# A change to a kernel

A Trainium2 kernel in raw Bass. Each change is traced through the code before it is run; then its result is given, and at the end why.

## The inputs

From the reference program:

~~~python
kernel_name = 'mk_perceiver_d1_seqx_r4_20a85d'
~~~

The reference program's inputs, by name, type and shape:

~~~text
x: float32 [8, 64, 256]
ctx_768: float32 [8, 1601, 192]
mask_BxS2_bk0: bool [8, 1601]
L0_xattn_ln_x_g: float32 [192]
L0_xattn_ln_x_b: float32 [192]
L0_xattn_ln_l_g: float32 [256]
L0_xattn_ln_l_b: float32 [256]
L0_xattn_qn_g: float32 [64]
L0_xattn_kn_g: float32 [64]
L0_xattn_Wq: float32 [256, 256]
L0_xattn_Wkv: float32 [512, 192]
L0_xattn_Wlkv: float32 [512, 256]
L0_xattn_Wo: float32 [256, 256]
L0_xattn_bo: float32 [256]
L0_attn_mu0: float32 [256]
L0_attn_W_x0: float32 [160, 256]
L0_attn_W_x2: float32 [256, 160]
L0_attn_x_bias: float32 [5, 256]
L0_attn_W_r: float32 [128, 256]
L0_attn_W_w1: float32 [64, 256]
L0_attn_W_w2: float32 [128, 64]
L0_attn_b_w2: float32 [128]
L0_attn_W_k: float32 [128, 256]
L0_attn_W_v: float32 [256, 256]
L0_attn_W_g: float32 [256, 256]
L0_attn_bonus: float32 [4, 32]
L0_attn_gn_weight: float32 [256]
L0_attn_gn_bias: float32 [256]
L0_attn_W_o: float32 [256, 256]
L0_ffn_gate_w: float32 [16, 256]
L0_ffn_e_bias: float32 [16]
L0_ffn_gate_proj: float32 [16, 128, 256]
L0_ffn_up_proj: float32 [16, 128, 256]
L0_ffn_down_proj: float32 [16, 256, 128]
L0_ffn_shared_gate_w: float32 [128, 256]
L0_ffn_shared_up_w: float32 [128, 256]
L0_ffn_shared_down_w: float32 [256, 128]
~~~

## The kernel

This version passes the check below. Parts that the changes do not touch are left out, as marked.

~~~python
from contextlib import ExitStack
import numpy as np
import concourse.bass as bass
from concourse import mybir
F32 = mybir.dt.float32
BF16 = mybir.dt.bfloat16
U8 = mybir.dt.uint8
I32 = mybir.dt.int32
ALU = mybir.AluOpType
ACT = mybir.ActivationFunctionType
AX = mybir.AxisListType
P = 128
B, T, D = 8, 64, 256
S, DC = 1601, 192
H, DH = 4, 64
NT = B * T // P
HALF = DC // 2
W = HALF + 1
FULL = S // P
TAIL = S - FULL * P
NG = (FULL + 1) // 2 + 1
KEYS = S + T
NPAIR = H // 2
CH = 512
NCH = -(-KEYS // CH)
STEPS = NPAIR * NCH
NE, INTER, TOPK, TOPG, NGRP = 16, 128, 4, 2, 4
LEVELS = 6
LN_EPS = 1e-5
MASKED = -1e30
ARENA = 33600
NXH = 3
def constants():
    i = np.arange(P)
    same = i[:, None] // T == i[None, :] // T
    u, pos = i[:, None], i[None, :]
    sums = np.zeros((P, LEVELS, P), np.float32)
    pick = np.zeros((P, LEVELS, T), np.int32)
    for lv in range(LEVELS):
        m = 1 << lv
        right = (pos // m) % 2 == 1
        sums[:, lv] = same & (u // m == pos // m) & np.where(right, u < pos, u > pos)
        s, t = (i % T)[:, None], np.arange(T)[None, :]
        pick[:, lv] = (s // (2 * m) == t // (2 * m)) & ((s // m) % 2 == 0) & ((t // m) % 2 == 1)
    e = np.arange(NE)
    return {
        "c_ident": np.eye(P, dtype=np.float32),
        "c_sums": sums,
        "c_pick": pick,
        "c_head": (i[:, None] // 32 == np.arange(4)[None, :]).astype(np.float32),
        "c_row": (np.arange(B)[:, None, None] == np.arange(B)[None, :, None]).astype(np.float32) * np.ones((B, B, P), np.float32),
        "c_before": (e[None, :] < e[:, None]).astype(np.float32).reshape(1, NE * NE),
        "c_gbefore": (np.arange(4)[None, :] < np.arange(4)[:, None]).astype(np.float32).reshape(1, 16),
    }
def build(nc, a, out):
    x_dram = a["x"].rearrange("b t d -> (b t) d").rearrange("(i p) d -> p i d", p=P)
    out_dram = out.rearrange("b t d -> (b t) d").rearrange("(i p) d -> p i d", p=P)
    with ExitStack() as ctx:
        def sb(name, shape, dt=F32):
            return ctx.enter_context(nc.sbuf_tensor(name, shape, dt))
        def sem(name):
            return ctx.enter_context(nc.semaphore(name))
        ps = [ctx.enter_context(nc.psum_tensor(f"bank{i}", [P, 512], F32)) for i in range(8)]
        score_bank, k_bank, tx_bank, tp_bank, y_bank = ps[0:4], ps[4], ps[5], ps[6], ps[7]
        arena = sb("arena", [P, ARENA])
        def carve(at, *shapes):
            views = []
            for shape in shapes:
                n = int(np.prod(shape[1:]))
                v = arena[0:shape[0], at:at + n]
                if len(shape) == 3:
                    v = v.rearrange("p (a b) -> p a b", a=shape[1])
                if len(shape) == 4:
                    v = v.rearrange("p (a b c) -> p a b c", a=shape[1], b=shape[2])
                views.append(v)
                at += n
            assert at <= ARENA, at
            return (*views, at)
        ident = sb("ident", [P, P])
        sums = sb("sums", [P, LEVELS, P])
# ... lines 81 to 83 left out
        before = sb("before", [P, NE * NE])
# ... lines 85 to 97 left out
        bo = sb("bo", [1, D])
        wx0 = sb("wx0", [P, 2, 160])
        wx2a = sb("wx2a", [P, D])
        wx2b = sb("wx2b", [32, D])
        wr = sb("wr", [P, 2, 128])
        wk = sb("wk", [P, 2, 128])
        ww1 = sb("ww1", [P, 2, 64])
        ww2 = sb("ww2", [65, 128])
        wv = sb("wv", [P, 2, D])
        wg = sb("wg", [P, 2, D])
        wo2 = sb("wo2", [P, 2, D])
        gnw = sb("gnw", [P, D])
        gnb = sb("gnb", [P, D])
        gatew = sb("gatew", [P, 2, NE])
        ebias = sb("ebias", [P, NE])
        mask_bias = sb("mask_bias", [B, KEYS], BF16)
        X = sb("X", [P, NT, D])
        big = sb("big", [P, NT, D])
        st = sb("st", [P, NT, 6])
        mv = sb("mv", [P, NT, 2])
        rs = sb("rs", [P, NT])
        xT = sb("xT", [P, 2, B * T])
        qkss = sb("qkss", [P, 2 * NT * H])
        qkr = sb("qkr", [P, 2 * NT * H])
        oT = sb("oT", [P, NPAIR, B * T])
        *cx, at = carve(0, *[(P, FULL + 1, DC)] * 2)
        *xh, at = carve(at, *[(P, FULL + 1, 2 * W)] * NXH)
        at_kT1 = at + NPAIR * S
        *kT, at = carve(at, *[(P, NPAIR, S)] * 2)
        *pr, at = carve(at, *[(P, KEYS)] * 2)
        *pT, at = carve(at, *[(P, 4, P)] * 2)
        *xhT, at = carve(at, *[(W, 2, 256)] * 2)
        *kn, at = carve(at, *[(P, 512)] * 2)
        xn, wkv_raw, rowsel_f, _ = carve(at_kT1, (P, NT, D), (HALF, 2, 2 * D), (B, B, P))
        mask_in, _ = carve(at_kT1 - NPAIR * S, (B, S))
        mask_in = mask_in.bitcast(I32)
        ksq, qk, qb, klT, vlat, at = carve(at, (P, 512), (P, 2, NT, D), (P, B * NPAIR, P), (P, NPAIR, B * T), (T, B, D))
        cst = sb("cst", [P, 2, 2, 6])
        cmv = sb("cmv", [P, 2, 2, 2])
        crs = sb("crs", [P, 2, 2])
        kss = sb("kss", [P, 2, 8])
        kr = sb("kr", [P, 2, 8])
        mx = sb("mx", [P, 2, NCH])
        nm = sb("nm", [P, 2])
        ls = sb("ls", [P, 2, NCH])
        lsum = sb("lsum", [P, 2])
        rl = sb("rl", [P, 2])
        plat = sb("plat", [P, T])
        plT = sb("plT", [T, P])
        ysb = sb("ysb", [P, 2 * W])
        yT = sb("yT", [W, 2, P])
        eg, eu, ed, at = carve(0, (P, NE + 1, 2 * INTER), (P, NE + 1, 2 * INTER), (P, NE + 1, D))
        eg = eg.rearrange("p e (c i) -> p e c i", c=2)
        eu = eu.rearrange("p e (c i) -> p e c i", c=2)
        *mixed, at_mixed = carve(at, *[(P, 2, B * T)] * 5)
        sil0, sil1, inter0, inter1, at_pw = carve(at, *[(P, B * T)] * 4)
        sil, inter = [sil0, sil1], [inter0, inter1]
        pw, _ = carve(at_pw, (P, 2, NT * NE * NE))
        pw = [pw[:, k].rearrange("p (i a b) -> p i a b", i=NT, a=NE) for k in range(2)]
        *tmix, at = carve(at_mixed, *[(P, B * T)] * 2)
        delta, xpa, rT, rkT, ew, vn, sg, ex, ruk, aT, on, acc, at = carve(
            at, (P, 2, B * T), (P, B * T), (P, B * T), (P, B * T), (P, NT, 128), (P, NT, D), (P, NT, D), (P, LEVELS, B * T),
            (P, B * T), (P, NT, H * T), (P, NT, D), (P, NT, D))
        aT = aT.rearrange("p i (h t) -> p i h t", h=H)
        xpb = sb("xpb", [32, B * T])
        wt = sb("wt", [65, B * T])
        dcoef = sb("dcoef", [P, NT, 4])
        hs = sb("hs", [P, 4, NT * H])
        fe = sb("fe", [P, 12, NT, NE])
        fg = sb("fg", [P, 8, NT, NGRP])
        gw = sb("gw", [P, 3, NT, 16])
        x_in = sem("x_in"); setup_in = sem("setup_in"); mixer_in = sem("mixer_in"); expert_in = sem("expert_in")
        ctx_in = [sem(f"ctx_in{i}") for i in range(2)]
        stored = sem("stored")
        pool_const = sem("pool_const"); mask_ready = sem("mask_ready")
        ln_stats = sem("ln_stats"); ln_aggr = sem("ln_aggr"); ln_rstd = sem("ln_rstd"); ln_out = sem("ln_out")
        tok_T = sem("tok_T"); tok_T_evac = sem("tok_T_evac")
        wkv_bias = sem("wkv_bias"); wkv_ready = sem("wkv_ready")
        lat_mm = sem("lat_mm"); lat_evac = sem("lat_evac")
        vlat_mm = sem("vlat_mm"); vlat_evac = sem("vlat_evac")
        lat_sq = sem("lat_sq"); lat_ss = sem("lat_ss"); lat_r = sem("lat_r"); lat_n = sem("lat_n")
        lat_nT = sem("lat_nT"); lat_nT_evac = sem("lat_nT_evac");
        cstat = sem("cstat"); caggr = sem("caggr"); crstd = sem("crstd"); xh_ready = sem("xh_ready")
        xhT_mm = sem("xhT_mm"); xhT_evac = sem("xhT_evac")
        k_mm = sem("k_mm"); k_sq = sem("k_sq"); k_ss = sem("k_ss"); k_r = sem("k_r"); k_n = sem("k_n")
        kT_mm = sem("kT_mm"); kT_evac = sem("kT_evac")
        score_mm = sem("score_mm"); chunk_max = sem("chunk_max"); row_max = sem("row_max")
        exp_done = sem("exp_done"); row_sum = sem("row_sum"); row_inv = sem("row_inv"); plat_ready = sem("plat_ready")
        pT_mm = sem("pT_mm"); pT_evac = sem("pT_evac"); y_mm = sem("y_mm"); y_evac = sem("y_evac")
        yT_mm = sem("yT_mm"); yT_evac = sem("yT_evac"); o_mm = sem("o_mm"); o_evac = sem("o_evac")
        res_mm = sem("res_mm"); res_add = sem("res_add")
        d_ready = sem("d_ready"); xx_ready = sem("xx_ready"); xp_mm = sem("xp_mm"); xp_act = sem("xp_act")
        mu_mm = sem("mu_mm"); mu_use = sem("mu_use"); mixed_ready = sem("mixed_ready")
        r_mm = sem("r_mm"); r_evac = sem("r_evac"); kk_mm = sem("kk_mm"); kk_evac = sem("kk_evac")
        w1_mm = sem("w1_mm"); w1_act = sem("w1_act"); w2_mm = sem("w2_mm"); w2_act = sem("w2_act")
        v_mm = sem("v_mm"); v_evac = sem("v_evac"); g_mm = sem("g_mm"); g_act = sem("g_act")
        e_mm = sem("e_mm"); e_act = sem("e_act"); ruk_ready = sem("ruk_ready"); dc_mm = sem("dc_mm")
        level_ready = sem("level_ready"); a_zero = sem("a_zero"); a_mm = sem("a_mm"); a_pick = sem("a_pick")
        av_mm = sem("av_mm"); vec = sem("vec"); o_cent = sem("o_cent"); o_sq = sem("o_sq")
        gn_var = sem("gn_var"); gn_r = sem("gn_r"); o_gated = sem("o_gated"); oT2_mm = sem("oT2_mm"); oT2_evac = sem("oT2_evac")
        gate_mm = sem("gate_mm"); gate_exp = sem("gate_exp"); comb_ready = sem("comb_ready")
        gu_mm = sem("gu_mm"); silu = sem("silu"); inter_ready = sem("inter_ready"); down_mm = sem("down_mm"); acc_done = sem("acc_done")
        pool_tick = sem("pool_tick"); vec_tick = sem("vec_tick")
        def rows(t):
            return P if t < FULL else TAIL
        def tiles(g):
            return [2 * g, 2 * g + 1] if 2 * g + 1 < FULL else [2 * g]
        groups = B * NG
        chunks = B * STEPS
        steps = (B + 1) * (STEPS) + STEPS + 0
        def group_of(u):
            b, k = divmod(u, STEPS)
            return b * NG + k if b < B and k < NG else None
        def chunk_of(u):
            m = u - STEPS
            return m if 0 <= m < chunks else None
        def lag(u, n):
            return chunk_of(u - n) if u >= n else None
        def span(c):
            return c * CH, min(KEYS, (c + 1) * CH)
        def key_tiles(c):
            return [(t, t * P, t * P + rows(t)) for t in range(4 * c, min(4 * c + 4, FULL + 1))]
        block = ctx.enter_context(nc.Block())
        def kn_sq(i):
            return pr[i // 2][:, (i % 2) * 512:(i % 2 + 1) * 512]
# ... lines 223 to 274 left out
        SETUP = 8 * 16
        MIXER = 22 * 16
        EXPERT = 6 * 16
        @block.gpsimd
        def _(pool):
            tick = [0]
            def then(ins):
                tick[0] += 1
                ins.then_inc(pool_tick, 1)
                pool.wait_ge(pool_tick, tick[0])
# ... lines 285 to 293 left out
            def rstd(n):
                pool.wait_ge(ln_aggr, n + 1)
                then(pool.tensor_scalar(rs[:], mv[:, :, 1], LN_EPS, None, ALU.add))
                pool.tensor_tensor(rs[:], rs[:], neg_half[:, 0:NT], ALU.pow).then_inc(ln_rstd, 1)
            def group_rstd(n):
                pool.wait_ge(caggr, n + 1)
                k, r = len(tiles(n % NG)), rows(tiles(n % NG)[0])
                then(pool.tensor_scalar(crs[0:r, n % 2, 0:k], cmv[0:r, n % 2, 0:k, 1], LN_EPS, None, ALU.add))
                pool.tensor_tensor(crs[0:r, n % 2, 0:k], crs[0:r, n % 2, 0:k], neg_half[0:r, 0:k], ALU.pow).then_inc(crstd, 1)
# ... lines 303 to 310 left out
            pool.wait_ge(lat_ss, 2 * NT)
            then(pool.tensor_scalar(qkr[:], qkss[:], 1.0 / DH, 1e-16, ALU.mult, ALU.max))
            pool.tensor_tensor(qkr[:], qkr[:], neg_half[:, 0:2 * NT * H], ALU.pow).then_inc(lat_r, 1)
            for u in range(steps):
                n = group_of(u)
                if n is None:
                    continue
                if n + 2 < groups:
                    group_rstd(n + 2)
                pool.wait_ge(k_ss, n + 1)
                k, r = 4 * len(tiles(n % NG)), rows(tiles(n % NG)[0])
                then(pool.tensor_scalar(kr[0:r, n % 2, 0:k], kss[0:r, n % 2, 0:k], 1.0 / DH, 1e-16, ALU.mult, ALU.max))
                pool.tensor_tensor(kr[0:r, n % 2, 0:k], kr[0:r, n % 2, 0:k], neg_half[0:r, 0:k], ALU.pow).then_inc(k_r, 1)
            rstd(2)
            pool.wait_ge(gn_var, 1)
            then(pool.tensor_scalar(hs[:, 2, :], hs[:, 1, :], 1.0 / DH, LN_EPS, ALU.mult, ALU.add))
            pool.tensor_tensor(hs[:, 2, :], hs[:, 2, :], neg_half[:, 0:NT * H], ALU.pow).then_inc(gn_r, 1)
            rstd(3)
        @block.tensor
        def _(pe):
            def mm(out_, l, r, start=True, stop=True):
                return nc.tensor.matmul(out_, l, r, start=start, stop=stop)
            pe.wait_ge(setup_in, SETUP)
            for c in range(2):
                last = mm(ps[6][0:1, :], lnx_b[:, c:c + 1], wkv_raw[:, c, :], c == 0, c == 1)
            last.then_inc(wkv_bias, 1)
            pe.wait_ge(ln_out, 2 * NT)
            for i in range(NT):
                for c in range(2):
                    last = nc.tensor.transpose(ps[c][:, i * P:(i + 1) * P], big[:, i, c * P:(c + 1) * P], ident[:])
            last.then_inc(tok_T, 1)
            pe.wait_ge(tok_T_evac, 2)
            for i in range(NT):
                for c in range(2):
                    mm(ps[2 + i][:, 0:D], xT[:, c, i * P:(i + 1) * P], wq[:, c, :], c == 0, c == 1)
                for c in range(2):
                    last = mm(ps[2 + i][:, D:2 * D], xT[:, c, i * P:(i + 1) * P], wlkv[:, c, 0:D], c == 0, c == 1)
                last.then_inc(lat_mm, 1)
            for b in range(B):
                bank = ps[(0, 1, 6, 7)[b // 2]]
                if b // 2 == 2:
                    pe.wait_ge(wkv_ready, 1)
                for c in range(2):
                    last = mm(bank[0:T, (b % 2) * D:(b % 2 + 1) * D], xT[:, c, b * T:(b + 1) * T], wlkv[:, c, D:2 * D], c == 0, c == 1)
                last.then_inc(vlat_mm, 1)
            pe.wait_ge(lat_n, 2)
            pe.wait_ge(lat_ss, 2 * NT)
            for j in range(2):
                for pair in range(NPAIR):
                    for i in range(NT):
                        last = nc.tensor.transpose(ps[2 + 2 * j + pair][:, i * P:(i + 1) * P], qk[:, j, i, pair * P:(pair + 1) * P], ident[:])
                    last.then_inc(lat_nT, 1)
            pe.wait_ge(lat_nT_evac, 1)
            pe.wait_ge(vlat_evac, 4)
            pe.wait_ge(wkv_ready, 1)
            pe.wait_ge(mask_ready, 2)
            def turn_context(n):
                b, g = divmod(n, NG)
                pe.wait_ge(xh_ready, n + 1)
                if n >= 2:
                    pe.wait_ge(kT_evac, n - 1)
                for i, t in enumerate(tiles(g)):
                    for c in range(2):
                        last = nc.tensor.transpose(tx_bank[0:W, c * 256 + i * P:c * 256 + i * P + rows(t)],
                                                   xh[b % NXH][0:rows(t), t, c * W:(c + 1) * W], ident[0:rows(t), 0:rows(t)])
                last.then_inc(xhT_mm, 1)
            def keys(n):
                g = n % NG
                pe.wait_ge(xhT_evac, n + 1)
                if n >= 1:
                    pe.wait_ge(k_n, n)
                for i, t in enumerate(tiles(g)):
                    for c in range(2):
                        k = W - c
                        last = mm(k_bank[0:rows(t), i * D:(i + 1) * D], xhT[n % 2][0:k, c, i * P:i * P + rows(t)], wkv[0:k, c, 0:D], c == 0, c == 1)
                last.then_inc(k_mm, 1)
            def turn_keys(n):
                g = n % NG
                pe.wait_ge(k_n, n + 1)
                if n + 1 < groups:
                    pe.wait_ge(xhT_evac, n + 2)
                for i, t in enumerate(tiles(g)):
                    for pair in range(NPAIR):
                        last = nc.tensor.transpose(tx_bank[:, pair * 256 + i * P:pair * 256 + i * P + rows(t)],
                                                   kn[n % 2][0:rows(t), i * D + pair * P:i * D + (pair + 1) * P], ident[0:rows(t), 0:rows(t)])
                last.then_inc(kT_mm, 1)
            def scores(m):
                b, k = divmod(m, STEPS)
                pair, c = divmod(k, NCH)
                lo, hi = span(c)
                if m >= NCH:
                    pe.wait_ge(exp_done, m - NCH + 1)
                pe.wait_ge(kT_evac, b * NG + min(2 * c + 2, NG))
                bank = score_bank[c][:, 0:hi - lo]
                mm(bank, rowsel[:, b, :], mask_bias[:, lo:hi], True, False)
                q = qb[:, b * NPAIR + pair, :]
                if hi <= S:
                    last = mm(bank, q, kT[b % 2][:, pair, lo:hi], False, True)
                else:
                    mm(bank[:, 0:S - lo], q, kT[b % 2][:, pair, lo:S], False, False)
                    last = mm(bank[:, S - lo:hi - lo], q, klT[:, pair, b * T:(b + 1) * T], False, True)
                last.then_inc(score_mm, 1)
            def turn_probs(m):
                c = m % NCH
                j = m // NCH
                pe.wait_ge(exp_done, m + 1)
                if m >= 1:
                    pe.wait_ge(pT_evac, m)
                for i, (t, lo, hi) in enumerate(key_tiles(c)):
                    last = nc.tensor.transpose(tp_bank[0:hi - lo, i * P:(i + 1) * P], pr[j % 2][:, lo:hi], ident[:])
                if c == NCH - 1:
                    pe.wait_ge(plat_ready, j + 1)
                    last = nc.tensor.transpose(tp_bank[0:T, P:2 * P], plat[:], ident[:])
                last.then_inc(pT_mm, 1)
            def context_sum(m):
                b = m // STEPS
                c = m % NCH
                j = m // NCH
                pe.wait_ge(pT_evac, m + 1)
                if c == 0 and j >= 1:
                    pe.wait_ge(y_evac, j)
                for i, (t, lo, hi) in enumerate(key_tiles(c)):
                    last = mm(y_bank[:, 0:2 * W - 1], pT[m % 2][0:hi - lo, i, :], xh[b % NXH][0:hi - lo, t, 0:2 * W - 1], t == 0, t == FULL)
                if c == NCH - 1:
                    last.then_inc(y_mm, 1)
            def turn_sum(j):
                pe.wait_ge(y_evac, j + 1)
                pe.wait_ge(pT_evac, NCH * (j + 1) + (1 if NCH * (j + 1) < chunks else 0))
                nc.tensor.transpose(tp_bank[0:W, 0:P], ysb[:, 0:W], ident[:])
                nc.tensor.transpose(tp_bank[0:HALF, P:2 * P], ysb[:, W:2 * W - 1], ident[:]).then_inc(yT_mm, 1)
            def head_out(j):
                b, pair = divmod(j, NPAIR)
                pe.wait_ge(yT_evac, 2 * (j + 1))
                if NCH * (j + 1) + 1 < chunks:
                    pe.wait_ge(pT_evac, NCH * (j + 1) + 2)
                bank = tp_bank[:, 0:P]
                cols = slice(D + pair * P, D + (pair + 1) * P)
                mm(bank, wkv[0:W, 0, cols], yT[0:W, 0, :], True, False)
                mm(bank, wkv[0:HALF, 1, cols], yT[0:HALF, 1, :], False, False)
                mm(bank, vlat[:, b, pair * P:(pair + 1) * P], plT[:], False, True).then_inc(o_mm, 1)
            turn_context(0)
            for u in range(steps):
                n, m = group_of(u), chunk_of(u)
                prev = group_of(u - 1) if u else None
                if prev is not None:
                    turn_keys(prev)
                if n is not None:
                    keys(n)
                    if n + 1 < groups:
                        turn_context(n + 1)
                m6, m7 = lag(u, 6), lag(u, 7)
                if m6 is not None and m6 % NCH == NCH - 1:
                    turn_sum(m6 // NCH)
                if m7 is not None and m7 % NCH == NCH - 1:
                    head_out(m7 // NCH)
                if m is not None:
                    scores(m)
                if m6 is not None and m6 % NCH == NCH - 1:
                    pe.wait_ge(yT_evac, 2 * (m6 // NCH + 1))
                if m7 is not None and m7 % NCH == NCH - 1:
                    pe.wait_ge(o_evac, 2 * (m7 // NCH + 1))
                if lag(u, 4) is not None:
                    turn_probs(lag(u, 4))
                if lag(u, 5) is not None:
                    context_sum(lag(u, 5))
            pe.wait_ge(o_evac, 2 * NPAIR * B)
            pe.wait_ge(mixer_in, MIXER)
            for i in range(NT):
                for c in range(NPAIR):
                    mm(ps[i][:, 0:D], oT[:, c, i * P:(i + 1) * P], wo[:, c, :], c == 0, False)
                mm(ps[i][:, 0:D], ones_row[:], bo[:], False, True).then_inc(res_mm, 1)
            def turn_tokens(n, src):
                pe.wait_ge(ln_out, NT * n)
                for i in range(NT):
                    for c in range(2):
                        last = nc.tensor.transpose(ps[4 + c][:, i * P:(i + 1) * P], src[:, i, c * P:(c + 1) * P], ident[:])
                last.then_inc(tok_T, 1)
# ... lines 488 to 495 left out
            def rates(i):
                for c in range(2):
                    s = 2 * i + c
                    if s >= 4:
                        pe.wait_ge(mu_use, s - 3)
                    if i < 4:
                        l, r = wx2a[32 * i:32 * i + 32, c * P:(c + 1) * P], xpa[32 * i:32 * i + 32, :]
                    else:
                        l, r = wx2b[:, c * P:(c + 1) * P], xpb[:]
                    nc.tensor.matmul(ps[s % 4][:], l, r, start=True, stop=True, tile_position=(32 * (i % 4), 0)).then_inc(mu_mm, 1)
# ... lines 506 to 596 left out
            def down(e):
                pe.wait_ge(inter_ready, e + 1)
                for i in range(NT):
                    if e >= 2 and i % 2 == 0:
                        pe.wait_ge(acc_done, (e - 2) * NT + i + 2)
                    last = mm(ps[4 + 2 * (e % 2) + i // 2][:, (i % 2) * D:(i % 2 + 1) * D], inter[e % 2][:, i * P:(i + 1) * P], ed[:, e, :])
                    if i % 2:
                        last.then_inc(down_mm, 1)
# ... lines 605 to 614 left out
        @block.scalar
        def _(act):
            A = nc.scalar.activation
            act.wait_ge(setup_in, SETUP)
            act.wait_ge(tok_T, 1)
            for c in range(2):
                A(xT[:, c, :], ps[c][:], ACT.Identity, bias=lnl_b[:, c:c + 1], scale=lnl_g[:, c:c + 1]).then_inc(tok_T_evac, 1)
            for i in range(NT):
                act.wait_ge(lat_mm, i + 1)
                A(kn_sq(i), ps[2 + i][:], ACT.Square).then_inc(lat_sq, 1)
            for j in range(4):
                act.wait_ge(vlat_mm, 2 * j + 2)
                A(vlat[:, 2 * j:2 * j + 2, :], ps[(0, 1, 6, 7)[j]][0:T, :], ACT.Copy).then_inc(vlat_evac, 1)
            act.wait_ge(lat_nT, 4)
            act.wait_ge(pool_const, 1)
            act.wait_ge(lat_r, 1)
            for pair in range(NPAIR):
                for h in range(2):
                    part = slice(h * DH, (h + 1) * DH)
                    A(qb[part, pair::NPAIR, h * T:(h + 1) * T], ps[2 + pair][part, :].rearrange("p (b t) -> p b t", b=B), ACT.Copy,
                      scale=qkg[part, 0:1])
                last = A(klT[:, pair, :], ps[4 + pair][:], ACT.Copy)
            last.then_inc(lat_nT_evac, 1)
            def evac_context(n):
                act.wait_ge(xhT_mm, n + 1)
                k = 256 if n % NG < NG - 1 else TAIL
                A(xhT[n % 2][:, :, 0:k], tx_bank[0:W, :].rearrange("p (c k) -> p c k", c=2)[:, :, 0:k], ACT.Copy).then_inc(xhT_evac, 1)
            def square_keys(n):
                act.wait_ge(k_mm, n + 1)
                if n >= 1:
                    act.wait_ge(k_ss, n)
                r, k = rows(tiles(n % NG)[0]), D * len(tiles(n % NG))
                A(ksq[0:r, 0:k], k_bank[0:r, 0:k], ACT.Square).then_inc(k_sq, 1)
            def evac_keys(n):
                b, g = divmod(n, NG)
                act.wait_ge(kT_mm, n + 1)
                k = 256 if g < NG - 1 else TAIL
                A(kT[b % 2][:, :, 256 * g:256 * g + k], tx_bank[:].rearrange("p (c k) -> p c k", c=2)[:, :, 0:k], ACT.Copy).then_inc(kT_evac, 1)
            def exponentials(m):
                j, c = divmod(m, NCH)
                act.wait_ge(row_max, j + 1)
                lo, hi = span(c)
                A(pr[j % 2][:, lo:hi], score_bank[c][:, 0:hi - lo], ACT.Exp, bias=nm[:, j % 2:j % 2 + 1], accum_out=ls[:, j % 2, c:c + 1]).then_inc(exp_done, 1)
            evac_context(0)
            for u in range(steps):
                n = group_of(u)
                prev = group_of(u - 1) if u else None
                if prev is not None:
                    evac_keys(prev)
                m4 = lag(u, 4)
                if m4 is not None and m4 % NCH < NCH - 1:
                    exponentials(m4)
                    if m4 % NCH == NCH - 2:
                        exponentials(m4 + 1)
                if n is not None:
                    square_keys(n)
                    if n + 1 < groups:
                        evac_context(n + 1)
                m6, m7 = lag(u, 6), lag(u, 7)
                if m6 is not None and m6 % NCH == NCH - 1:
                    j = m6 // NCH
                    act.wait_ge(yT_mm, j + 1)
                    A(yT[:, 0, :], tp_bank[0:W, 0:P], ACT.Copy).then_inc(yT_evac, 1)
                    A(yT[0:HALF, 1, :], tp_bank[0:HALF, P:2 * P], ACT.Copy).then_inc(yT_evac, 1)
                if m7 is not None and m7 % NCH == NCH - 1:
                    j = m7 // NCH
                    b, pair = divmod(j, NPAIR)
                    act.wait_ge(o_mm, j + 1)
                    for h in range(2):
                        part = slice(h * DH, (h + 1) * DH)
                        A(oT[part, pair, b * T:(b + 1) * T], tp_bank[part, h * T:(h + 1) * T], ACT.Copy).then_inc(o_evac, 1)
            act.wait_ge(mixer_in, MIXER)
            act.wait_ge(tok_T, 2)
            for c in range(2):
                A(xT[:, c, :], ps[4 + c][:], ACT.Copy).then_inc(tok_T_evac, 1)
            act.wait_ge(xp_mm, 1)
            A(xpa[:], ps[6][:], ACT.Tanh).then_inc(xp_act, 1)
            A(xpb[:], ps[7][0:32, :], ACT.Tanh).then_inc(xp_act, 1)
            act.wait_ge(r_mm, 1)
            A(rT[:], ps[4][:], ACT.Copy).then_inc(r_evac, 1)
            act.wait_ge(w1_mm, 1)
            A(wt[0:64, :], ps[5][0:64, :], ACT.Tanh).then_inc(w1_act, 1)
            act.wait_ge(kk_mm, 1)
            A(rkT[:], ps[6][:], ACT.Copy).then_inc(kk_evac, 1)
            act.wait_ge(w2_mm, 1)
            A(ew[:], ps[7][:], ACT.Exp).then_inc(w2_act, 1)
            for j in range(2):
                act.wait_ge(v_mm, j + 1)
                A(vn[:, 2 * j:2 * j + 2, :], ps[j][:], ACT.Copy).then_inc(v_evac, 1)
            for s in range(2 * NT):
                i, half = divmod(s, 2)
# ... lines 706 to 713 left out
            for c in range(2):
                A(delta[:, c, :], ps[c][:], ACT.Copy).then_inc(oT2_evac, 1)
            act.wait_ge(tok_T, 3)
            for c in range(2):
                A(xT[:, c, :], ps[4 + c][:], ACT.Copy).then_inc(tok_T_evac, 1)
            act.wait_ge(gate_mm, 1)
            A(fe[:, 0], ps[6][:, 0:NT * NE], ACT.Exp, scale=-1.0).then_inc(gate_exp, 1)
# ... lines 721 to 726 left out
        def _(dve):
            V = nc.vector
            tick = [0]
            def then(ins):
                tick[0] += 1
                ins.then_inc(vec_tick, 1)
                dve.wait_ge(vec_tick, tick[0])
            def norm_tokens(n, src, dst):
                for i in range(NT):
                    V.bn_stats(st[:, i, :], src[:, i, :]).then_inc(ln_stats, 1)
                dve.wait_ge(ln_stats, NT * (n + 1))
                for i in range(NT):
                    last = V.bn_aggr(mv[:, i, :], st[:, i, :])
                last.then_inc(ln_aggr, 1)
                dve.wait_ge(ln_rstd, n + 1)
                for i in range(NT):
                    V.tensor_scalar(dst[:, i, :], src[:, i, :], mv[:, i, 0:1], rs[:, i:i + 1], ALU.subtract, ALU.mult).then_inc(ln_out, 1)
# ... lines 744 to 748 left out
            for c in range(2):
                V.tensor_scalar(wkv[0:HALF, c, :], wkv_raw[:, c, :], lnx_g[:, c:c + 1], None, ALU.mult)
            V.scalar_tensor_tensor(qkg[:], qg[:], DH ** -0.5, kg[:], ALU.mult, ALU.mult)
            dve.wait_ge(wkv_bias, 1)
            V.tensor_copy(wkv[HALF:W, 0, :], ps[6][0:1, :]).then_inc(wkv_ready, 1)
            def group_stats(n):
                b, g = divmod(n, NG)
                if g == 0:
                    dve.wait_ge(ctx_in[b % 2], 32 * (b // 2 + 1))
                for i, t in enumerate(tiles(g)):
                    last = V.bn_stats(cst[0:rows(t), n % 2, i, :], cx[b % 2][0:rows(t), t, :])
                last.then_inc(cstat, 1)
                dve.wait_ge(cstat, n + 1)
                for i, t in enumerate(tiles(g)):
                    last = V.bn_aggr(cmv[0:rows(t), n % 2, i, :], cst[0:rows(t), n % 2, i, :])
                last.then_inc(caggr, 1)
            def normalise(n):
                b, g = divmod(n, NG)
                dve.wait_ge(crstd, n + 1)
                for i, t in enumerate(tiles(g)):
                    r = rows(t)
                    last = V.tensor_scalar(xh[b % NXH][0:r, t, :].rearrange("p (c w) -> p c w", c=2)[:, :, 0:HALF],
                                           cx[b % 2][0:r, t, :].rearrange("p (c w) -> p c w", c=2),
                                           cmv[0:r, n % 2, i, 0:1], crs[0:r, n % 2, i:i + 1], ALU.subtract, ALU.mult)
                last.then_inc(xh_ready, 1)
            dve.wait_ge(pool_const, 1)
            group_stats(0)
            group_stats(1)
            for i in range(NT):
                dve.wait_ge(lat_sq, i + 1)
                sq = kn_sq(i).rearrange("p (j h d) -> p j h d", j=2, h=H)
                for j in range(2):
                    V.tensor_reduce(qkss[:, (j * NT + i) * H:(j * NT + i + 1) * H], sq[:, j], AX.X, ALU.add).then_inc(lat_ss, 1)
            normalise(0)
            normalise(1)
            dve.wait_ge(lat_r, 1)
            for i in range(NT):
                for j in range(2):
                    last = V.tensor_tensor(qk[:, j, i, :].rearrange("p (h d) -> p h d", h=H), ps[2 + i][:, j * D:(j + 1) * D].rearrange("p (h d) -> p h d", h=H),
                                           qkr[:, (j * NT + i) * H:(j * NT + i + 1) * H].unsqueeze(2).broadcast_to([P, H, DH]), ALU.mult)
                    if i == NT - 1:
                        last.then_inc(lat_n, 1)
            def key_sums(n):
                dve.wait_ge(k_sq, n + 1)
                r, k = rows(tiles(n % NG)[0]), len(tiles(n % NG))
                V.tensor_reduce(kss[0:r, n % 2, 0:4 * k], ksq[0:r, 0:D * k].rearrange("p (h d) -> p h d", d=DH), AX.X, ALU.add).then_inc(k_ss, 1)
            def scale_keys(n):
                dve.wait_ge(k_r, n + 1)
                r, k = rows(tiles(n % NG)[0]), len(tiles(n % NG))
                V.tensor_tensor(kn[n % 2][0:r, 0:D * k].rearrange("p (h d) -> p h d", d=DH), k_bank[0:r, 0:D * k].rearrange("p (h d) -> p h d", d=DH),
                                kr[0:r, n % 2, 0:4 * k].unsqueeze(2).broadcast_to([r, 4 * k, DH]), ALU.mult).then_inc(k_n, 1)
            def maxima(m):
                j, c = divmod(m, NCH)
                lo, hi = span(c)
                dve.wait_ge(score_mm, m + 1)
                V.tensor_reduce(mx[:, j % 2, c:c + 1], score_bank[c][:, 0:hi - lo], AX.X, ALU.max).then_inc(chunk_max, 1)
                if c == NCH - 1:
                    dve.wait_ge(chunk_max, m + 1)
                    V.tensor_reduce(nm[:, j % 2:j % 2 + 1], mx[:, j % 2, :], AX.X, ALU.max, negate=True).then_inc(row_max, 1)
            def latent_probs(j):
                dve.wait_ge(exp_done, NCH * (j + 1))
                V.tensor_reduce(lsum[:, j % 2:j % 2 + 1], ls[:, j % 2, :], AX.X, ALU.add).then_inc(row_sum, 1)
                dve.wait_ge(row_sum, j + 1)
                V.reciprocal(rl[:, j % 2:j % 2 + 1], lsum[:, j % 2:j % 2 + 1]).then_inc(row_inv, 1)
                dve.wait_ge(row_inv, j + 1)
                V.tensor_scalar(plat[:], pr[j % 2][:, S:KEYS], rl[:, j % 2:j % 2 + 1], None, ALU.mult).then_inc(plat_ready, 1)
            def evac_probs(m):
                j, c = divmod(m, NCH)
                dve.wait_ge(pT_mm, m + 1)
                if c < NCH - 1:
                    V.tensor_copy(pT[m % 2][:].rearrange("p i q -> p (i q)"), tp_bank[:]).then_inc(pT_evac, 1)
                else:
                    V.tensor_copy(plT[:], tp_bank[0:T, P:2 * P])
                    V.tensor_copy(pT[m % 2][0:TAIL, 0, :], tp_bank[0:TAIL, 0:P]).then_inc(pT_evac, 1)
            def evac_sum(j):
                dve.wait_ge(y_mm, j + 1)
                V.tensor_scalar(ysb[:, 0:2 * W - 1], y_bank[:, 0:2 * W - 1], rl[:, j % 2:j % 2 + 1], None, ALU.mult).then_inc(y_evac, 1)
            for u in range(steps):
                n, m = group_of(u), chunk_of(u)
                m4, m5 = lag(u, 4), lag(u, 5)
                if n is not None:
                    if n + 2 < groups:
                        group_stats(n + 2)
                    key_sums(n)
                    if n + 2 < groups:
                        normalise(n + 2)
                if m4 is not None and m4 % NCH == NCH - 1:
                    latent_probs(m4 // NCH)
                if n is not None:
                    scale_keys(n)
                if m is not None:
                    maxima(m)
                if m4 is not None:
                    evac_probs(m4)
                if m5 is not None and m5 % NCH == NCH - 1:
                    evac_sum(m5 // NCH)
            for i in range(NT):
                dve.wait_ge(res_mm, i + 1)
                V.tensor_tensor(X[:, i, :], X[:, i, :], ps[i][:, 0:D], ALU.add).then_inc(res_add, 1)
            dve.wait_ge(res_add, NT)
            norm_tokens(2, X, big)
            for c in range(2):
                dve.wait_ge(tok_T_evac, 3 + c)
                xv = xT[:, c, :].rearrange("p (b t) -> p b t", b=B)
                dv = delta[:, c, :].rearrange("p (b t) -> p b t", b=B)
                V.tensor_tensor(dv[:, :, 1:T], xv[:, :, 0:T - 1], xv[:, :, 1:T], ALU.subtract)
                V.tensor_scalar(dv[:, :, 0:1], xv[:, :, 0:1], -1.0, None, ALU.mult).then_inc(d_ready, 1)
            dve.wait_ge(mixer_in, MIXER)
            for c in range(2):
                dve.wait_ge(d_ready, c + 1)
                V.scalar_tensor_tensor(mixed[0][:, c, :], delta[:, c, :], mu0[:, c:c + 1], xT[:, c, :], ALU.mult, ALU.add).then_inc(xx_ready, 1)
            for i in range(5):
                for c in range(2):
                    s = 2 * i + c
                    dve.wait_ge(mu_mm, s + 1)
                    V.scalar_tensor_tensor(tmix[s % 2][:], ps[s % 4][:], xbias[:, c, i:i + 1], delta[:, c, :], ALU.add, ALU.mult).then_inc(mu_use, 1)
                    dve.wait_ge(mu_use, s + 1)
                    V.tensor_tensor(mixed[i][:, c, :], tmix[s % 2][:], xT[:, c, :], ALU.add).then_inc(mixed_ready, 1)
            V.memset(aT[:], 0.0).then_inc(a_zero, 1)
            dve.wait_ge(r_evac, 1)
            dve.wait_ge(kk_evac, 1)
            V.scalar_tensor_tensor(ruk[:], rT[:], bonus[:, 0:1], rkT[:], ALU.mult, ALU.mult).then_inc(ruk_ready, 1)
            dve.wait_ge(e_act, 2 * NT)
# ... lines 872 to 890 left out
            hv = lambda t_: t_[:].rearrange("p i (h d) -> p (i h) d", h=H)
            then(V.tensor_tensor(hv(on), hv(vn), dcoef[:].rearrange("p i h -> p (i h)").unsqueeze(2).broadcast_to([P, NT * H, DH]), ALU.mult))
            dve.wait_ge(av_mm, NT)
            for i in range(NT):
# ... lines 895 to 898 left out
            then(V.tensor_reduce(hs[:, 0, :], hv(on), AX.X, ALU.add))
            then(V.tensor_scalar(hs[:, 3, :], hs[:, 0, :], 1.0 / DH, None, ALU.mult))
            V.tensor_tensor(hv(on), hv(on), hs[:, 3, :].unsqueeze(2).broadcast_to([P, NT * H, DH]), ALU.subtract).then_inc(o_cent, 1)
            dve.wait_ge(o_sq, 1)
            V.tensor_reduce(hs[:, 1, :], hv(big), AX.X, ALU.add).then_inc(gn_var, 1)
            dve.wait_ge(gn_r, 1)
            then(V.tensor_tensor(hv(on), hv(on), hs[:, 2, :].unsqueeze(2).broadcast_to([P, NT * H, DH]), ALU.mult))
            then(V.tensor_tensor(on[:], on[:], gnw[:].unsqueeze(1).broadcast_to([P, NT, D]), ALU.mult))
            then(V.tensor_tensor(on[:], on[:], gnb[:].unsqueeze(1).broadcast_to([P, NT, D]), ALU.add))
# ... lines 908 to 914 left out
            F = lambda k: fe[:, k]
# ... lines 916 to 921 left out
            G = lambda k: fg[:, k].rearrange("p i g -> p (i g)").unsqueeze(2)
            V.tensor_tensor(G(0), q4[:, :, 0:1], q4[:, :, 1:2], ALU.max)
            V.tensor_tensor(G(1), q4[:, :, 0:1], q4[:, :, 1:2], ALU.min)
            V.tensor_tensor(G(2), q4[:, :, 2:3], q4[:, :, 3:4], ALU.max)
            then(V.tensor_tensor(G(3), q4[:, :, 2:3], q4[:, :, 3:4], ALU.min))
            V.tensor_tensor(G(4), G(0), G(2), ALU.max)
            V.tensor_tensor(G(5), G(0), G(2), ALU.min)
            then(V.tensor_tensor(G(6), G(1), G(3), ALU.max))
            then(V.tensor_tensor(G(5), G(5), G(6), ALU.max))
            then(V.tensor_tensor(G(7), G(4), G(5), ALU.add))
            def ranks(src, n, table, w_, dst):
                other = src.unsqueeze(2).broadcast_to([P, NT, n, n])
                own = src.unsqueeze(3).broadcast_to([P, NT, n, n])
                V.tensor_tensor(w_[0], other, own, ALU.is_gt)
                then(V.tensor_tensor(w_[1], other, own, ALU.is_equal))
                m_ = lambda k: w_[k].rearrange("p i a b -> p i (a b)")
                then(V.tensor_tensor(m_(1), m_(1), table.unsqueeze(1).broadcast_to([P, NT, n * n]), ALU.mult))
                then(V.tensor_tensor(m_(1), m_(1), m_(0), ALU.add))
                then(V.tensor_reduce(dst, w_[1].rearrange("p i a b -> p (i a) b"), AX.X, ALU.add))
# ... lines 941 to 951 left out
            def gated(e):
                dve.wait_ge(silu, e + 1)
                dve.wait_ge(gu_mm, 2 * e + 2)
                if e >= 2:
                    dve.wait_ge(down_mm, 2 * (e - 1))
                V.tensor_tensor(inter[e % 2][:], sil[e % 2][:], ps[2 * (e % 2) + 1][:], ALU.mult).then_inc(inter_ready, 1)
            def accumulate(e):
                for i in range(NT):
                    dve.wait_ge(down_mm, 2 * e + i // 2 + 1)
                    if e >= 1:
                        dve.wait_ge(acc_done, NT * (e - 1) + i + 1)
                    y = ps[4 + 2 * (e % 2) + i // 2][:, (i % 2) * D:(i % 2 + 1) * D]
                    if e < NE:
                        V.scalar_tensor_tensor(acc[:, i, :], y, fe[:, 7, i, e:e + 1], acc[:, i, :], ALU.mult, ALU.add).then_inc(acc_done, 1)
                    else:
                        V.tensor_tensor(acc[:, i, :], acc[:, i, :], y, ALU.add).then_inc(acc_done, 1)
            for e in range(NE + 1):
# ... lines 969 to 972 left out
def kernel(**inputs):
# ... lines 974 to 996 left out
    aps = {k: nc.dram_tensor(f"in_{k}", v.shape, mybir.dt.from_np(v.dtype), kind="ExternalInput").ap() for k, v in arrays.items()}
    out = nc.dram_tensor("out_0", (B, T, D), F32, kind="ExternalOutput").ap()
# ... lines 999 to 1002 left out
~~~

## The check

Each version is built for the chip and then run in the instruction-level simulator with its race detector on. The run must end, and the outputs must be finite and agree with the reference within bounds. A version can fail by a data race, a semaphore race, a deadlock, NaN or inf, wrong values, a read of memory that it has not written, or a refusal by the build. The simulator fills memory that was never written with NaN and refuses most reads of bytes that still belong to an earlier tile.

## Change 1, to the kernel above

~~~diff
--- before.py
+++ after.py
@@ -28,7 +28,7 @@
 LEVELS = 6
 LN_EPS = 1e-5
 MASKED = -1e30
-ARENA = 33600
+ARENA = 34600
 NXH = 3
 def constants():
     i = np.arange(P)
@@ -128,6 +128,7 @@
         *pT, at = carve(at, *[(P, 4, P)] * 2)
         *xhT, at = carve(at, *[(W, 2, 256)] * 2)
         *kn, at = carve(at, *[(P, 512)] * 2)
+        *kraw, at = carve(at, *[(P, 512)] * 2)
         xn, wkv_raw, rowsel_f, _ = carve(at_kT1, (P, NT, D), (HALF, 2, 2 * D), (B, B, P))
         mask_in, _ = carve(at_kT1 - NPAIR * S, (B, S))
         mask_in = mask_in.bitcast(I32)
@@ -179,7 +180,7 @@
         lat_nT = sem("lat_nT"); lat_nT_evac = sem("lat_nT_evac");
         cstat = sem("cstat"); caggr = sem("caggr"); crstd = sem("crstd"); xh_ready = sem("xh_ready")
         xhT_mm = sem("xhT_mm"); xhT_evac = sem("xhT_evac")
-        k_mm = sem("k_mm"); k_sq = sem("k_sq"); k_ss = sem("k_ss"); k_r = sem("k_r"); k_n = sem("k_n")
+        k_mm = sem("k_mm"); k_sq = sem("k_sq"); k_evac = sem("k_evac"); k_ss = sem("k_ss"); k_r = sem("k_r"); k_n = sem("k_n")
         kT_mm = sem("kT_mm"); kT_evac = sem("kT_evac")
         score_mm = sem("score_mm"); chunk_max = sem("chunk_max"); row_max = sem("row_max")
         exp_done = sem("exp_done"); row_sum = sem("row_sum"); row_inv = sem("row_inv"); plat_ready = sem("plat_ready")
@@ -364,11 +365,15 @@
             pe.wait_ge(vlat_evac, 4)
             pe.wait_ge(wkv_ready, 1)
             pe.wait_ge(mask_ready, 2)
+            turned, keys_turned = [0], [0]
             def turn_context(n):
                 b, g = divmod(n, NG)
                 pe.wait_ge(xh_ready, n + 1)
-                if n >= 2:
-                    pe.wait_ge(kT_evac, n - 1)
+                if n:
+                    pe.wait_ge(xhT_evac, n)
+                if keys_turned[0]:
+                    pe.wait_ge(kT_evac, keys_turned[0])
+                turned[0] = n + 1
                 for i, t in enumerate(tiles(g)):
                     for c in range(2):
                         last = nc.tensor.transpose(tx_bank[0:W, c * 256 + i * P:c * 256 + i * P + rows(t)],
@@ -378,7 +383,7 @@
                 g = n % NG
                 pe.wait_ge(xhT_evac, n + 1)
                 if n >= 1:
-                    pe.wait_ge(k_n, n)
+                    pe.wait_ge(k_evac, n)
                 for i, t in enumerate(tiles(g)):
                     for c in range(2):
                         k = W - c
@@ -387,13 +392,15 @@
             def turn_keys(n):
                 g = n % NG
                 pe.wait_ge(k_n, n + 1)
-                if n + 1 < groups:
-                    pe.wait_ge(xhT_evac, n + 2)
+                pe.wait_ge(xhT_evac, turned[0])
+                if n:
+                    pe.wait_ge(kT_evac, n)
                 for i, t in enumerate(tiles(g)):
                     for pair in range(NPAIR):
                         last = nc.tensor.transpose(tx_bank[:, pair * 256 + i * P:pair * 256 + i * P + rows(t)],
                                                    kn[n % 2][0:rows(t), i * D + pair * P:i * D + (pair + 1) * P], ident[0:rows(t), 0:rows(t)])
                 last.then_inc(kT_mm, 1)
+                keys_turned[0] = n + 1
             def scores(m):
                 b, k = divmod(m, STEPS)
                 pair, c = divmod(k, NCH)
@@ -451,7 +458,7 @@
             turn_context(0)
             for u in range(steps):
                 n, m = group_of(u), chunk_of(u)
-                prev = group_of(u - 1) if u else None
+                prev = group_of(u - 2) if u >= 2 else None
                 if prev is not None:
                     turn_keys(prev)
                 if n is not None:
@@ -645,6 +652,9 @@
                     act.wait_ge(k_ss, n)
                 r, k = rows(tiles(n % NG)[0]), D * len(tiles(n % NG))
                 A(ksq[0:r, 0:k], k_bank[0:r, 0:k], ACT.Square).then_inc(k_sq, 1)
+                if n >= 2:
+                    act.wait_ge(k_n, n - 1)
+                A(kraw[n % 2][0:r, 0:k], k_bank[0:r, 0:k], ACT.Copy).then_inc(k_evac, 1)
             def evac_keys(n):
                 b, g = divmod(n, NG)
                 act.wait_ge(kT_mm, n + 1)
@@ -658,7 +668,7 @@
             evac_context(0)
             for u in range(steps):
                 n = group_of(u)
-                prev = group_of(u - 1) if u else None
+                prev = group_of(u - 2) if u >= 2 else None
                 if prev is not None:
                     evac_keys(prev)
                 m4 = lag(u, 4)
@@ -794,8 +804,11 @@
                 V.tensor_reduce(kss[0:r, n % 2, 0:4 * k], ksq[0:r, 0:D * k].rearrange("p (h d) -> p h d", d=DH), AX.X, ALU.add).then_inc(k_ss, 1)
             def scale_keys(n):
                 dve.wait_ge(k_r, n + 1)
+                dve.wait_ge(k_evac, n + 1)
+                if n >= 2:
+                    dve.wait_ge(kT_mm, n - 1)
                 r, k = rows(tiles(n % NG)[0]), len(tiles(n % NG))
-                V.tensor_tensor(kn[n % 2][0:r, 0:D * k].rearrange("p (h d) -> p h d", d=DH), k_bank[0:r, 0:D * k].rearrange("p (h d) -> p h d", d=DH),
+                V.tensor_tensor(kn[n % 2][0:r, 0:D * k].rearrange("p (h d) -> p h d", d=DH), kraw[n % 2][0:r, 0:D * k].rearrange("p (h d) -> p h d", d=DH),
                                 kr[0:r, n % 2, 0:4 * k].unsqueeze(2).broadcast_to([r, 4 * k, DH]), ALU.mult).then_inc(k_n, 1)
             def maxima(m):
                 j, c = divmod(m, NCH)
@@ -826,16 +839,17 @@
             for u in range(steps):
                 n, m = group_of(u), chunk_of(u)
                 m4, m5 = lag(u, 4), lag(u, 5)
+                prev = group_of(u - 1) if u else None
+                if n is not None and n + 2 < groups:
+                    group_stats(n + 2)
+                if prev is not None:
+                    scale_keys(prev)
                 if n is not None:
-                    if n + 2 < groups:
-                        group_stats(n + 2)
                     key_sums(n)
                     if n + 2 < groups:
                         normalise(n + 2)
                 if m4 is not None and m4 % NCH == NCH - 1:
                     latent_probs(m4 // NCH)
-                if n is not None:
-                    scale_keys(n)
                 if m is not None:
                     maxima(m)
                 if m4 is not None:
~~~

### Trace

1. Hunks in order.
 - `ARENA` goes from 33600 to 34600 floats.
 - `kraw`, two `[P, 512]` views, is carved after `kn`, so `ksq`, `qk`, `qb`, `klT` and `vlat` move up by 1024 floats.
 - Semaphore `k_evac` is added.
 - `turn_context` waits `xhT_evac` n and `kT_evac` at `keys_turned[0]`, in place of `kT_evac` n-1.
 - `keys` waits `k_evac` n in place of `k_n` n (bank 4).
 - `turn_keys` waits `xhT_evac` at `turned[0]` and `kT_evac` n (bank 5).
 - PE and ACT take `prev` from u-2.
 - `square_keys` gains a Copy from `k_bank` to `kraw[n % 2]`.
 - `scale_keys` reads `kraw`, waits `k_evac` and `kT_mm`, and runs one step later, ahead of `key_sums`.

2. Constants: FULL=12, TAIL=65, NG=7, KEYS=1665, NCH=4, STEPS=8, groups=56, chunks=64, steps=80. Group n runs at u=8b+g, and u=7, 15, ... have none.

3. Does the arena hold it? cx 4992, xh 7566 (12558), kT 6404 (18962), pr 3330 (22292), pT 1024, xhT 1024, kn 1024 (25364), kraw 1024 (26388). Then 512+2048+2048+1024+2048=7680 gives 34068, below 34600. The `at_kT1` overlays end at 15760+3072=18832, before `pr`. The later-phase carve ends at 30976. `kraw` aliases nothing in its own phase.

4. Does SBUF hold it? The arena is 138400 bytes, 4000 more than before. Printed tensors plus likely sizes for the omitted ones come to roughly 205 to 208 thousand of about 212,800 bytes. Lines 81 to 83 and 85 to 97 are left out, so the exact total cannot be formed. No printed line shows an overflow.

5. Bank 4: may `keys(n)` overwrite data still being read? Its readers are now Square and Copy, both on ACT. Copy carries `.then_inc(k_evac, 1)` and follows Square. ScalarE is strict FIFO in the Trainium skill's PSUM page, so Square is behind that increment too. DVE no longer reads `k_bank`, so dropping the `k_n` wait exposes no reader. `pe.wait_ge(k_evac, n)` closes this.

6. Is `kraw` reuse ordered? For n=2 at u=2, ACT waits `k_n` 1, set by `scale_keys(0)`, the reader of slot 0. For n=7 it waits 6, meaning group 5, which used slot 1. The read is guarded by `dve.wait_ge(k_evac, n + 1)`. Tail group 6 writes 65 rows by 256 columns and reads the same extent, so nothing unwritten is touched.

7. Is `kn` reuse ordered? `scale_keys(2)` at DVE u=3 waits `kT_mm` 1, from `turn_keys(0)` at PE u=2. `scale_keys(8)` at u=10 waits 7, from `turn_keys(6)` at u=8. Each wait names the transposes that read the same slot.

8. Bank 5 is shared by both transposes.
 - u=0: `turn_context(1)` waits `xhT_evac` 1, and `keys_turned` is 0.
 - u=1: `turn_context(2)` waits `xhT_evac` 2.
 - u=2: `turn_keys(0)` waits `xhT_evac` 3, since `turned` is 3. Then `turn_context(3)` waits `kT_evac` 1.
 - u=7: `turn_keys(5)` waits `xhT_evac` 8 and `kT_evac` 5.
 - u=8: `turn_keys(6)` waits `kT_evac` 6, then `turn_context(8)` waits `kT_evac` 7.
 Every write follows the evacuation of all earlier contents.

9. Can PE and ACT block over this order? ACT at u runs `evac_keys(prev)`, exponentials, `square_keys(n)`, `evac_context(n+1)`. PE at u=2 needs `xhT_evac` 3 from ACT u=1, whose inputs `k_mm` 2 and `xhT_mm` 3 come from PE u=1. ACT's first task at u=2 then takes `kT_mm` 1 from PE's first task at u=2. At u=8 both choose group 6; at u=9 both choose None; at u=64 both choose 55. Counts line up.

10. DVE and Pool cycles. `scale_keys(n-1)` at DVE u needs `k_r` n from Pool u-1, fed by `key_sums(n-1)` at DVE u-1, and `k_evac` n from ACT u-1. ACT's Copy at u-1 needs `k_n` n-2, which DVE gives at u-2. Pool at u needs `caggr` for n+2 first, and `group_stats(n + 2)` still leads the DVE body. `key_sums(n)` needs only Square at ACT u, whose `k_sq` increment precedes the new wait. No cycle appears.

11. Could the attention part stall? At u=12, PE `scores(4)` waits `exp_done` 1, from `exponentials(0)` at ACT u=12. That stands after `evac_keys(prev=group_of(10)=9)`, fed by PE's first task at u=12. It also needs `row_max` 1 from `maxima(3)` at DVE u=11. DVE at u=11 first runs `scale_keys(9)`... that needs correcting: `group_of(10)` is 1·7+2=9, so this is right. It needs `k_r` 10, `k_evac` 10 and `kT_mm` 8, the last from `turn_keys(7)` at PE u=10. All come from earlier steps. `latent_probs` now precedes no `scale_keys`, and its `exp_done` comes from u-1.

12. Are kT contents ready and not overwritten? `scores(8b)` at u=8b+8 waits `kT_evac` 7b+2. Chunk c=3 at u=8b+11 waits 7b+7, given by `evac_keys(7b+6)` at u=8b+8. Overwriting by batch b+2 starts at u=8b+18, behind `kT_mm` from PE transposes issued after the last `scores` of batch b at u=8b+15. MATMULs complete in program order. This holds.

13. `kss`/`kr` slots: `key_sums(n)` rewrites the slot of n-2 after `scale_keys(n-2)` waited `k_r` n-1. Pool's `kr(n)` follows `k_ss` n+1, behind `scale_keys(n-2)` on DVE. `ksq` keeps its `k_ss` n wait. For `xhT`, `evac_context(n+1)` follows `xhT_mm` n+2, behind `keys(n-1)`.

14. xh reuse: `normalise` of batch b's first group at u=8(b-1)+5 follows `evac_sum` waiting `y_mm` at 8(b-1)+4, unchanged by the reordering.

15. Operand legality: ACT reads fp32 PSUM and writes fp32 SBUF. The DVE multiply has two SBUF inputs, both starting at partition 0. All is permitted. The drain also completes: `scale_keys(55)` runs at DVE u=63 and `evac_keys(55)` at u=64.

16. The loads on the omitted lines (223 to 274) may wait on semaphores of this phase; none of the counts for `k_n`, `kT_evac` or `xh_ready` changes in total or meaning.

17. Weighing: no fault was found. The riskiest new access is the shared use of bank 5 under the two-step lag, closed by `pe.wait_ge(xhT_evac, turned[0])` with `pe.wait_ge(kT_evac, keys_turned[0])`. The remaining doubt is the unseen part of the SBUF total. The version is expected to pass.

Verdict before the run: it passes the check (chance of passing: 90 in 100).

### Result

The version passed the check.

## Why change 1 passed

A near version failed with a data race:

~~~text
PsumBankConflict: PSUM bank conflict (core 0): PE WRITE(bank5) and the earlier Activation READ(bank5) both use PSUM bank 5, partitions 0-31, and nothing orders them: the earlier instruction is Activation instruction #44 and engine PE is only synchronized with Activation instructions through #43.
Prior Instruction I-3421 : ACT Activation wait:S[kT_mm]>=6 out=[dt.float32@arena_set+13838:[[34600, 128], [1601, 2], [1, 256]]] in=[dt.float32@bank5_set:[[512, 128], [1, 512]], 0, 1, 0] func=ActivationFunctionType.Copy  update:S[kT_evac]++1
[cut]
~~~

From that version to this one:

~~~diff
--- before.py
+++ after.py
@@ -370,4 +370,6 @@
                 b, g = divmod(n, NG)
                 pe.wait_ge(xh_ready, n + 1)
+                if n:
+                    pe.wait_ge(xhT_evac, n)
                 if keys_turned[0]:
                     pe.wait_ge(kT_evac, keys_turned[0])
@@ -391,5 +393,7 @@
                 g = n % NG
                 pe.wait_ge(k_n, n + 1)
-                pe.wait_ge(xhT_evac, min(turned[0], groups))
+                pe.wait_ge(xhT_evac, turned[0])
+                if n:
+                    pe.wait_ge(kT_evac, n)
                 for i, t in enumerate(tiles(g)):
                     for pair in range(NPAIR):
~~~

The two-step lag leaves a spot where two key transposes follow each other in `tx_bank` (bank 5). At u=7 `group_of(7)` is None, so PE runs `turn_keys(5)` and no `turn_context`. At u=8 its first task is `turn_keys(6)`. Its wait `xhT_evac` 8 is met by ACT at u=6, and `k_n` 7 rests on `k_evac` 7, also from ACT at u=6. Both come before `evac_keys(5)`, which reads bank 5 at ACT u=7. The `kT_evac` wait in `turn_context(8)` comes too late.

What keeps it right is `if n: pe.wait_ge(kT_evac, n)` in `turn_keys`, here 6. The near version lacked it. Its message names the Activation read with `kT_mm` >= 6, and the output offset 13838 is 12558 + 5·256, so this is `evac_keys(5)`. PE was synchronised only through the instruction before it. The PE write is not named; it is likely `turn_keys(6)`.

The rule is in the message: two engines on one bank and quadrant must be ordered. The Trainium skill's PSUM page says the same. The added `xhT_evac` wait in `turn_context` repeats one that `keys(n-1)` has already made, and dropping `min(turned[0], groups)` changes nothing, since `turned[0]` never exceeds 56.

The trace in hindsight. The forecast was right. Step 8 decided it: at u=8 "`turn_keys(6)` waits `kT_evac` 6" is exactly the edge the near version lacked.

Step 17 is false where bank 5 is "closed by `pe.wait_ge(xhT_evac, turned[0])` with `pe.wait_ge(kT_evac, keys_turned[0])`": the near version had the same effective pair and raced; the closing line is `pe.wait_ge(kT_evac, n)` in `turn_keys`.

Step 11 is false in "DVE at u=11 first runs `scale_keys(9)`": `group_stats(12)` runs first; its conclusion stands.

Step 4 estimated the SBUF total with left-out allocations, and step 16 rested on left-out lines. The result settles that the build fits and that the simulator finds no race or deadlock. It settles nothing about a chip run.

To carry over. When a pipeline lag changes and several producers share a PSUM bank, trace the step where one producer is skipped, and check that the next write waits for the evacuation of the immediately preceding write, including one by the same producer.
